# Batched transformer stack: four small attentions, two wide attentions, three MLPs

A Trainium2 kernel in raw Bass, and a series of changes to it. Each change is traced through the code, then its result is given.

The kernel runs a fixed sequence of stages over B = 4 batch items: attentions (`a0`, `a2`, the context attention `2c`, `a3`), two wide attentions with a learned key over G1 = 4 head groups, three MLPs, and a normalisation between them. The sync engine issues the loads and the final stores, the tensor engine does matmuls and transposes into eight PSUM banks, the scalar engine does exponentials, GELU and copies, the vector engine does maxima, sums and residual adds on `x_rows`, and Pool raises `ms` to the power -0.5 into `rstd`. Buffers such as `kvT`, `g_qkv`, `probs` and `z` are reused from turn to turn and from stage to stage. All order between engines comes from semaphores that only count up. A `Tally` per stage turns a name, a turn and a step into a threshold, starting from the counts that earlier stages left in `base`.

## The inputs

The reference program's inputs, by name, type and shape:

~~~text
x: float32 [4, 256, 256]
ctx_2048: float32 [4, 256, 256]
mask_BxS2_ik0: int32 [4, 256]
mask_1x1xSxS2_fc1: float32 [1, 1, 256, 256]
mask_Bx1xSxS2_ff1: float32 [4, 1, 256, 256]
mask_Bx1xSxS2_ff0: float32 [4, 1, 256, 256]
L0_xattn_q_w: float32 [256, 256]
L0_xattn_q_b: float32 [256]
L0_xattn_kv_w: float32 [256, 512]
L0_xattn_kv_b: float32 [512]
L0_xattn_out_w: float32 [256, 256]
L0_xattn_out_b: float32 [256]
L0_xattn_postnorm_w: float32 [256]
L0_xattn_mlp_w1: float32 [256, 1024]
L0_xattn_mlp_b1: float32 [1024]
L0_xattn_mlp_w2: float32 [1024, 256]
L0_xattn_mlp_b2: float32 [256]
L1_xattn_ln1_scale: float32 [256]
L1_xattn_ln1_offset: float32 [256]
L1_xattn_wq1: float32 [256, 2048]
L1_xattn_bq1: float32 [2048]
L1_xattn_wk1: float32 [256, 2048]
L1_xattn_bk1: float32 [2048]
L1_xattn_wv1: float32 [256, 2048]
L1_xattn_bv1: float32 [2048]
L1_xattn_wo1: float32 [2048, 256]
L1_xattn_bo1: float32 [256]
L1_xattn_bias_k1: float32 [1, 1, 16, 128]
L1_xattn_bias_v1: float32 [1, 1, 16, 128]
L1_xattn_ln2_scale: float32 [256]
L1_xattn_ln2_offset: float32 [256]
L1_xattn_wq2: float32 [256, 2048]
L1_xattn_bq2: float32 [2048]
L1_xattn_wk2: float32 [256, 2048]
L1_xattn_bk2: float32 [2048]
L1_xattn_wv2: float32 [256, 2048]
L1_xattn_bv2: float32 [2048]
L1_xattn_wo2: float32 [2048, 256]
L1_xattn_bo2: float32 [256]
L1_xattn_bias_k2: float32 [1, 1, 16, 128]
L1_xattn_bias_v2: float32 [1, 1, 16, 128]
L1_xattn_ln_mlp_scale: float32 [256]
L1_xattn_ln_mlp_offset: float32 [256]
L1_xattn_w_fc1: float32 [256, 1024]
L1_xattn_b_fc1: float32 [1024]
L1_xattn_w_fc2: float32 [1024, 256]
L1_xattn_b_fc2: float32 [256]
L2_xattn_ln1_s: float32 [256]
L2_xattn_ln1_b: float32 [256]
L2_xattn_w_qkv: float32 [256, 768]
L2_xattn_b_qkv: float32 [768]
L2_xattn_w_ao: float32 [256, 256]
L2_xattn_b_ao: float32 [256]
L2_xattn_ln2_s: float32 [256]
L2_xattn_ln2_b: float32 [256]
L2_xattn_w_q: float32 [256, 256]
L2_xattn_b_q: float32 [256]
L2_xattn_w_kv: float32 [256, 512]
L2_xattn_b_kv: float32 [512]
L2_xattn_w_co: float32 [256, 256]
L2_xattn_b_co: float32 [256]
L2_xattn_ln3_s: float32 [256]
L2_xattn_ln3_b: float32 [256]
L2_xattn_w1: float32 [256, 1024]
L2_xattn_b1: float32 [1024]
L2_xattn_w2: float32 [1024, 256]
L2_xattn_b2: float32 [256]
L3_xattn_Wq: float32 [256, 256]
L3_xattn_bq: float32 [256]
L3_xattn_Wk: float32 [256, 64]
L3_xattn_bk: float32 [64]
L3_xattn_Wv: float32 [256, 64]
L3_xattn_bv: float32 [64]
L3_xattn_Wo: float32 [256, 256]
L3_xattn_bo: float32 [256]
L3_xattn_gamma: float32 [256]
L3_xattn_beta: float32 [256]
~~~

## The kernel

This version passes the check below. Parts that the changes do not touch are left out, as marked.

~~~python
from contextlib import ExitStack
import concourse.bass as bass
from concourse import mybir
ALU = mybir.AluOpType
ACT = mybir.ActivationFunctionType
AX = mybir.AxisListType
F32 = mybir.dt.float32
I32 = mybir.dt.int32
P = 128
B = 4
T = 256
D = 256
KT = D // P
QT = T // P
F = 4 * D
FT = F // P
SLOT = 32
QUAD = P // SLOT
BIG = -1.0e30
LOWEST = -3.0e38
G1, H1 = 4, 4
K1 = T + 1
COLS = ["q0", "k0", "b10", "post", "ln1s", "ln1o", "ln2s", "ln2o", "lnms", "lnmo", "b11",
        "l2s1", "l2b1", "q2", "k2", "l2s2", "l2b2", "q2c", "k2c", "l2s3", "l2b3", "b12", "q3", "k3",
        "bq1", "bk1", "key1", "bq2", "bk2", "key2"]
WIDTHS = dict.fromkeys(COLS, KT) | dict.fromkeys(["b10", "b11", "b12"], FT) | {"k3": 1} | dict.fromkeys(
    ["bq1", "bk1", "key1", "bq2", "bk2", "key2"], G1 * H1)
ROWS = ["v0", "o0", "m0", "o1", "o2", "m1", "v2", "o2s", "v2c", "o2c", "m2", "v3", "o3", "gamma", "beta"]
COL_AT = {n: sum(WIDTHS[m] for m in COLS[:i]) for i, n in enumerate(COLS)}
NCOL = sum(WIDTHS.values())
class Tally:
    def __init__(self, base, per):
        self.base, self.per = {n: base.get(n, 0) for n in per}, per
    def at(self, name, turn, k=0):
        return turn * self.per[name] + (self.base[name] + k)
    def since(self, name, turn, k):
        return self.at(name, turn, max(k, 0))
def small(name, **k):
    wide = dict(name=name, heads=16, dh=16, kv=KT, kinds="mult", qcol="q" + name, kcol="k" + name,
                head=lambda h: (h // 8, h % 8, h // 8, h), ktiles=2, marks="m16", vheads=16)
    return wide | k
SMALL = [
    small("0", kv=4, kinds="add", scale=1.0 / 16, vrow="v0", orow="o0", w=0, first="x"),
    small("2", scale=0.25, vrow="v2", orow="o2s", w=1, self_kv=True),
    small("2c", scale=0.25, vrow="v2c", orow="o2c", w=0),
    small("3", heads=32, dh=8, kinds="add", scale=8.0 ** -0.5, vrow="v3", orow="o3", w=1, marks="m8",
          vheads=8, ktiles=1,
          head=lambda h: (h % 4 // 2, h % 2 * 8 + h // 4, 0, h // 4)),
]
def build(nc, a):
    ctx = ExitStack()
    with ctx:
        def sb(name, shape, dt=F32):
            return ctx.enter_context(nc.sbuf_tensor(name, shape, dt))
        sems = {}
        def sem(name):
            if name not in sems:
                sems[name] = ctx.enter_context(nc.semaphore(name))
            return sems[name]
        bank = [ctx.enter_context(nc.psum_tensor(f"bank{i}", [P, 512], F32)) for i in range(8)]
# ... lines 61 to 92 left out
        pT1 = sb("pT1", [P, 2, QT, T])
        oT1 = sb("oT1", [P, H1, T])
        stats1 = sb("stats1", [P, 2, 4, QT])
        p_key = sb("p_key", [P, B * QT, G1 * H1])
        p_keyT = sb("p_keyT", [G1 * H1, T])
        p_key_b = sb("p_key_b", [P, QT, G1 * H1])
        key_out = sb("key_out", [G1 * H1, D])
        h1T = pT[:, 0:2, :, :].rearrange("p a t q -> p (a t) q")
        z = sb("z", [P, QT, D])
        bn = sb("bn", [P, QT, 6])
        mv = sb("mv", [P, QT, 2])
        ms = sb("ms", [P, QT])
        rstd = sb("rstd", [P, QT])
        def col(name, i):
            return cols[:, COL_AT[name] + i:COL_AT[name] + i + 1]
        def row(name):
            return rows[:, ROWS.index(name), :]
        def row2(name):
            return rows[:, ROWS.index(name):ROWS.index(name) + 1, :].to_broadcast([P, QT, D])
        base = {}
        N_SETUP = 3
        def stage(turns, per):
            t = Tally(base, per)
            for n, v in per.items():
                base[n] = base.get(n, 0) + turns * v
            return t
        def small_stage(c):
            nq, nh = c["heads"] // QUAD, c["heads"]
            return stage(B, dict(
                a_loaded={"0": 32, "2": 0, "2c": 16, "3": 16}[c["name"]], a_maskin=0 if c["name"] == "2" else 16,
                a_kv=int("self_kv" in c), a_mask=1, a_proj=5 if c["kv"] == 4 else 3, a_qout=KT,
                a_kout=c["ktiles"], a_vout=c["kv"], a_qone=nh, a_scores=nh,
                a_masked=nh if c["kinds"] == "mult" else 0, a_max=nh, a_negmax=nh, a_exp=nh, a_recip=nh,
                a_probs=nh, a_t=nh, a_tout=nh, a_pv=nq, a_oout=nq, a_y=1, a_resid=1, a_yout=1))
        def norm_stage(kind):
            n, turned = int(kind != "raw"), int(kind != "last")
            return stage(B, dict(l_bn=n, l_mv=n, l_ms=n, l_eps=n, l_rstd=n, l_z=1, l_t=turned, l_h=turned,
                                 l_gam=1 - turned, l_out=1 - turned, l_store=16 * (1 - turned)))
        def mlp_stage():
            return stage(B, dict(m_h=FT, m_gelu=FT, m_y=1, m_resid=1, m_out=1))
        def wide_stage():
            return stage(G1 * B, dict(b_loaded=16, b_proj=6, b_kq=4, b_v=2, b_scores=2 * H1, b_rmax=2 * H1, b_negmax=H1,
                                      b_exp=2 * H1, b_recip=H1, b_probs=H1, b_t=H1, b_tout=H1, b_pv=H1,
                                      b_oout=H1, b_y=1, b_yout=1))
        def group_stage():
            return stage(G1, dict(c_qkv=16, c_bv=16, c_o=32, c_key=1, c_keyout=1))
        def key_stage():
            return stage(B, dict(d_copy=1, d_t=1, d_tout=1, d_y=1, d_yout=1))
        S = {}
        S["a0"] = small_stage(SMALL[0])
        S["l0"] = norm_stage("rms")
        S["m0"] = mlp_stage()
# ... lines 145 to 156 left out
        S["m2"] = mlp_stage()
        S["l3t"] = norm_stage("raw")
        S["a3"] = small_stage(SMALL[3])
        S["l3"] = norm_stage("last")
        def end(st, name, turns=B):
            return S[st].base[name] + turns * S[st].per[name]
        block = ctx.enter_context(nc.Block())
        @block.sync
        def _(sp):
            def load(dst, src, name):
                sp.dma_start(dst, src).then_inc(sem(name), 16)
            load(ident[:, :], a["ident"], "s_const")
            load(marks["m16"][:, :], a["m16"], "s_const")
            load(marks["m8"][:, :], a["m8"], "s_const")
            load(cols[:, :], a["cols"], "s_const")
            load(hT[:, :, :, :], a["xT"].rearrange("b p k t -> p b k t"), "s_const")
            load(w_qkv[0][:, :, :, :], a["w_0"], "s_w0")
            load(w_o[0][:, :, :], a["wo_0"], "s_w0")
            load(rows[:, :, :].rearrange("p r d -> p (r d)"), a["rows"].to_broadcast([P, len(ROWS) * D]), "s_const")
            load(x_rows[:, :, :], a["x"], "s_const")
            def mlp_weights(n):
                load(w_m1[:, :, :], a[f"w1_{n}"], "s_wm")
                load(w_m2[:, :, :], a[f"w2_{n}"], "s_wm")
            def small_loads(c):
                st = S["a" + c["name"]]
                with sp.Fori(0, B) as b:
                    if "self_kv" not in c:
                        sp.wait_ge(sem("a_proj"), st.at("a_proj", b))
                        load(kvT[:, :, 0:T], a["ctxT"][b], "a_loaded")
                    if c["name"] == "0":
                        load(kvT[:, :, T:2 * T], a["xT"][b], "a_loaded")
                        sp.wait_ge(sem("a_mask"), st.at("a_mask", b))
                        load(mask_i[:, :], a["mask"][b].to_broadcast([P, T]), "a_maskin")
                    elif c["name"] != "2":
                        sp.wait_ge(sem("a_max"), st.at("a_max", b))
                        load(mask_m[:, :], a["mask_" + c["name"]][b], "a_maskin")
            mlp_weights(0)
            small_loads(SMALL[0])
            sp.wait_ge(sem("a_proj"), end("a0", "a_proj"))
            for j in (1, 2):
                gs, bs = S[f"g1{j}"], S[f"b1{j}"]
                with sp.Fori(0, G1) as g:
                    sp.wait_ge(sem("b_proj"), bs.at("b_proj", g * B))
                    load(g_qkv[:, :, :, :], a[f"g{j}"][g], "c_qkv")
                    load(kvT[:, :, 0:T], a["ctxT"][0], "b_loaded")
                    sp.wait_ge(sem("b_v"), bs.at("b_v", g * B))
                    load(g_bv[:, :], a[f"gbv{j}"][g].to_broadcast([P, H1 * P]), "c_bv")
                    sp.wait_ge(sem("c_key"), gs.at("c_key", g))
                    load(g_o[:, :, :], a[f"go{j}"][g], "c_o")
                    load(g_key_v[:, :, :], a[f"gkey{j}"][g], "c_o")
                    with sp.Fori(1, B) as b:
                        sp.wait_ge(sem("b_proj"), bs.at("b_proj", g * B + b))
                        load(kvT[:, :, 0:T], a["ctxT"][b], "b_loaded")
                if j == 1:
                    sp.wait_ge(sem("m_y"), end("m0", "m_y"))
                    mlp_weights(1)
                    load(w_qkv[1][:, :, :, :], a["w_2"], "s_w1")
                    load(w_o[1][:, 0:4, :], a["wo_2"], "s_w1")
                    sp.wait_ge(sem("a_y"), end("a0", "a_y"))
                    load(w_qkv[0][:, :, :, :], a["w_2c"], "s_w0")
                    load(w_o[0][:, :, :], a["wo_2c"], "s_w0")
            sp.wait_ge(sem("a_max"), end("a0", "a_max"))
            load(mask_m[:, :], a["mask_2"], "s_m2")
            small_loads(SMALL[1])
            sp.wait_ge(sem("m_y"), end("m1", "m_y"))
            mlp_weights(2)
            sp.wait_ge(sem("a_y"), end("a2", "a_y"))
            load(w_qkv[1][:, :, :, :], a["w_3"], "s_w1")
            load(w_o[1][:, :, :], a["wo_3"], "s_w1")
            small_loads(SMALL[2])
            small_loads(SMALL[3])
            st = S["l3"]
            with sp.Fori(0, B) as b:
                sp.wait_ge(sem("l_out"), st.at("l_out", b, 1))
                sp.dma_start(a["out"][b], z[:, :, :]).then_inc(sem("l_store"), 16)
            sp.wait_ge(sem("l_store"), end("l3", "l_store"))
        @block.tensor
        def _(pe):
            mm = nc.tensor.matmul
            def norm(name):
                st = S[name]
                with pe.Fori(0, B) as b:
                    pe.wait_ge(sem("l_z"), st.at("l_z", b, 1))
                    pe.wait_ge(sem("l_h"), st.at("l_h", b))
                    for q in range(QT):
                        for k in range(KT):
                            last = nc.tensor.transpose(bank[0][:, k * T + q * P:k * T + (q + 1) * P],
                                                       z[:, q, k * P:(k + 1) * P], ident[:, :])
                    last.then_inc(sem("l_t"), 1)
            def attention(c, wn):
# ... lines 247 to 251 left out
                with pe.Fori(0, B) as b:
# ... lines 253 to 256 left out
                    else:
                        pe.wait_ge(sem("a_loaded"), st.at("a_loaded", b, st.per["a_loaded"]))
                    for i in range(KT):
                        for k in range(KT):
                            last = mm(bank[0][:, i * T:(i + 1) * T], w[:, 0, k, i * P:(i + 1) * P],
                                      hT[:, b, k, :], start=(k == 0), stop=(k == KT - 1))
                    last.then_inc(sem("a_proj"), 1)
                    n = 1
                    for i in range(c["ktiles"]):
# ... lines 266 to 272 left out
                        if nkv == 4 or i == c["ktiles"] - 1:
                            last.then_inc(sem("a_proj"), 1)
                            n += 1
                    for t in range(nkv):
# ... lines 277 to 280 left out
                        if t % 2:
                            last.then_inc(sem("a_proj"), 1)
                    def scores(h):
                        pe.wait_ge(sem("a_qone"), st.at("a_qone", b, h + 1))
                        kt_ = c["head"](h)[2]
                        if h == 0:
                            pe.wait_ge(sem("a_kout"), st.at("a_kout", b, st.per["a_kout"]))
                            pe.wait_ge(sem("a_vout"), st.at("a_vout", b, st.per["a_vout"]))
                        lag = 2 if nkv == 4 else 4
                        if h >= lag:
                            free = "a_masked" if c["kinds"] == "mult" else "a_max"
                            pe.wait_ge(sem(free), st.at(free, b, h - lag + 1))
                        for q in range(QT):
                            out = bank[h % 2 * 2 + q][:, :] if nkv == 4 else bank[h % 4][:, q * T:(q + 1) * T]
                            last = mm(out, q_one[:, h % 4, q * P:(q + 1) * P], kT[:, kt_, 0:nkv * P],
                                      start=True, stop=True)
                        last.then_inc(sem("a_scores"), 1)
                    def transposes(h):
# ... lines 299 to 307 left out
                    def outputs(g):
                        pe.wait_ge(sem("a_tout"), st.at("a_tout", b, QUAD * (g + 1)))
                        pe.wait_ge(sem("a_oout"), st.since("a_oout", b, g))
                        for t in range(nkv):
                            for j in range(QUAD):
                                h = QUAD * g + j
                                last = mm(bank[6][SLOT * j:SLOT * (j + 1), 0:T],
                                          v_sb[:, t, c["head"](h)[3], :], pT[:, h % 6, t, :],
                                          start=(t == 0), stop=(t == nkv - 1), skip_group_check=True)
                        last.then_inc(sem("a_pv"), 1)
                    for i in range(nh + 4):
# ... lines 319 to 331 left out
            def mlp(n):
                st = S[f"m{n}"]
                pe.wait_ge(sem("s_wm"), 32 * (n + 1))
                with pe.Fori(0, B) as b:
                    for f in range(FT + 2):
                        if f < FT:
                            pe.wait_ge(sem("m_gelu"), st.since("m_gelu", b, f - 3))
                            for k in range(KT):
                                last = mm(bank[f % 4][:, 0:T], w_m1[:, k, f * P:(f + 1) * P],
                                          hT[:, b, k, :], start=(k == 0), stop=(k == KT - 1))
                            last.then_inc(sem("m_h"), 1)
                        if f >= 2:
                            if f == 2:
                                pe.wait_ge(sem("m_out"), st.at("m_out", b))
                            pe.wait_ge(sem("m_gelu"), st.at("m_gelu", b, f - 1))
                            for q in range(QT):
                                last = mm(bank[6 + q][:, 0:D], h1T[:, f - 2, q * P:(q + 1) * P],
                                          w_m2[:, f - 2, :], start=(f == 2), stop=(f == FT + 1))
                    last.then_inc(sem("m_y"), 1)
            def wide(j):
                gs, st = S[f"g1{j}"], S[f"b1{j}"]
                with pe.Fori(0, G1) as g:
                    with pe.Fori(0, B) as b:
                        u = g * B + b
                        pe.wait_ge(sem("c_qkv"), gs.at("c_qkv", g, 16))
                        pe.wait_ge(sem("b_loaded"), st.at("b_loaded", u, 16))
                        def kq(h):
                            i = [0, 3, 4, 5][h]
                            out = bank[2 + i % 2]
                            if h == 0:
                                pe.wait_ge(sem("b_kq"), st.at("b_kq", u))
                                pe.wait_ge(sem("b_v"), st.at("b_v", u))
                            elif h == 1:
                                pe.wait_ge(sem("b_v"), st.at("b_v", u, 1))
                            elif h == 2:
                                pe.wait_ge(sem("b_v"), st.at("b_v", u, 2))
                            else:
                                pe.wait_ge(sem("b_kq"), st.at("b_kq", u, 2))
                            for k in range(KT):
                                mm(out[:, 0:T], g_qkv[:, 1, k, h * P:(h + 1) * P], kvT[:, k, 0:T],
                                   start=(k == 0), stop=(k == KT - 1))
                            for k in range(KT):
                                last = mm(out[:, T:2 * T], g_qkv[:, 0, k, h * P:(h + 1) * P], hT[:, b, k, :],
                                          start=(k == 0), stop=(k == KT - 1))
                            last.then_inc(sem("b_proj"), 1)
                        def values(t):
                            if t == 1:
                                pe.wait_ge(sem("b_kq"), st.at("b_kq", u, 1))
                            for k in range(KT):
                                last = mm(bank[3 - t][:, :], kvT[:, k, t * P:(t + 1) * P], g_qkv[:, 2, k, :],
                                          start=(k == 0), stop=(k == KT - 1))
                            last.then_inc(sem("b_proj"), 1)
                        def scores(h):
                            pe.wait_ge(sem("b_kq"), st.at("b_kq", u, h + 1))
                            for q in range(QT):
                                pe.wait_ge(sem("b_exp"), st.since("b_exp", u, 2 * (h - 1) + q + 1))
                                mm(bank[q][:, 0:K1], qT1[:, h % 2, q * P:(q + 1) * P], kT1[:, h % 2, :],
                                   start=True, stop=True).then_inc(sem("b_scores"), 1)
                        def transposes(h):
                            pe.wait_ge(sem("b_probs"), st.at("b_probs", u, h + 1))
# ... lines 392 to 406 left out
                        def project(h):
                            pe.wait_ge(sem("b_oout"), st.at("b_oout", u, h + 1))
                            if h == 0:
                                pe.wait_ge(sem("b_yout"), st.at("b_yout", u))
                                pe.wait_ge(sem("c_keyout"), gs.at("c_keyout", g))
                                pe.wait_ge(sem("c_o"), gs.at("c_o", g, 32))
                            for q in range(QT):
                                last = mm(bank[[5, 7][q]][:, 0:D], oT1[:, h, q * P:(q + 1) * P], g_o[:, h, :],
# ... lines 415 to 444 left out
            def learned_key(j):
                st = S[f"d1{j}"]
                pe.wait_ge(sem("c_keyout"), end(f"g1{j}", "c_keyout", G1))
                pe.wait_ge(sem("b_yout"), end(f"b1{j}", "b_yout", G1 * B))
                with pe.Fori(0, B) as b:
                    pe.wait_ge(sem("d_copy"), st.at("d_copy", b, 1))
# ... lines 451 to 456 left out
                    for q in range(QT):
                        last = mm(bank[7][:, q * D:(q + 1) * D], p_keyT[:, q * P:(q + 1) * P], key_out[:, :],
                                  start=True, stop=True)
                    last.then_inc(sem("d_y"), 1)
            pe.wait_ge(sem("s_const"), 112)
            attention(SMALL[0], 32)
            norm("l0")
            pe.wait_ge(sem("l_h"), end("l0", "l_h"))
            mlp(0)
            for j in (1, 2):
                norm(f"l1{j}")
                pe.wait_ge(sem("l_h"), end(f"l1{j}", "l_h"))
                wide(j)
                learned_key(j)
            norm("l1m")
            pe.wait_ge(sem("l_h"), end("l1m", "l_h"))
            mlp(1)
            norm("l21")
            pe.wait_ge(sem("l_h"), end("l21", "l_h"))
            attention(SMALL[1], 32)
            norm("l22")
            pe.wait_ge(sem("l_h"), end("l22", "l_h"))
            attention(SMALL[2], 64)
            norm("l23")
            pe.wait_ge(sem("l_h"), end("l23", "l_h"))
            mlp(2)
            norm("l3t")
            pe.wait_ge(sem("l_h"), end("l3t", "l_h"))
            attention(SMALL[3], 64)
        @block.scalar
        def _(act):
            def norm(name, scale=None, offset=None):
                st = S[name]
                with act.Fori(0, B) as b:
                    act.wait_ge(sem("l_t"), st.at("l_t", b, 1))
                    for k in range(KT):
                        last = nc.scalar.activation(hT[:, b, k, :], bank[0][:, k * T:(k + 1) * T], ACT.Identity,
                                                    bias=col(offset, k) if offset else 0.0,
                                                    scale=col(scale, k) if scale else 1.0)
                    last.then_inc(sem("l_h"), 1)
            def attention(c):
                st = S["a" + c["name"]]
                nh, nkv = c["heads"], c["kv"]
                with act.Fori(0, B) as b:
                    for i in range(c["ktiles"]):
                        act.wait_ge(sem("a_proj"), st.at("a_proj", b, 2 + i if nkv == 4 else 2))
                        if i == 0:
                            act.wait_ge(sem("a_scores"), st.at("a_scores", b))
                        src = bank[1 + i][:, :] if nkv == 4 else bank[1][:, i * T:(i + 1) * T]
                        nc.scalar.activation(kT[:, i, 0:nkv * P], src, ACT.Identity,
                                             bias=col(c["kcol"], i)).then_inc(sem("a_kout"), 1)
                    for i in range(nh + 2):
                        if i < nh:
                            act.wait_ge(sem("a_negmax"), st.at("a_negmax", b, i + 1))
                            for q in range(QT):
                                s = probs[:, i % 3, q, 0:nkv * P]
                                last = nc.scalar.activation(s, s, ACT.Exp, bias=stats[:, i % 3, 1, q:q + 1],
                                                            scale=c["scale"], accum_out=stats[:, i % 3, 2, q:q + 1])
                            last.then_inc(sem("a_exp"), 1)
                        if i >= 2:
                            h = i - 2
                            act.wait_ge(sem("a_t"), st.at("a_t", b, h + 1))
                            act.wait_ge(sem("a_pv"), st.since("a_pv", b, (h - 6) // QUAD + 1))
                            for t in range(0, nkv, 2):
                                tb = bank[4 + t // 2] if nkv == 4 else bank[4 + h % 2]
                                last = nc.scalar.activation(pT[:, h % 6, t:t + 2, :].rearrange("p t q -> p (t q)"),
                                                            tb[:, :], ACT.Copy)
                            last.then_inc(sem("a_tout"), 1)
            def mlp(n, gelu):
                st = S[f"m{n}"]
                with act.Fori(0, B) as b:
                    act.wait_ge(sem("m_y"), st.at("m_y", b))
                    for f in range(FT):
                        act.wait_ge(sem("m_h"), st.at("m_h", b, f + 1))
                        nc.scalar.activation(h1T[:, f, :], bank[f % 4][:, 0:T], gelu,
                                             bias=col(f"b1{n}", f)).then_inc(sem("m_gelu"), 1)
            def wide(j):
                st = S[f"b1{j}"]
                scale = P ** -0.5
                with act.Fori(0, G1) as g:
                    with act.Fori(0, B) as b:
                        u = g * B + b
                        def kq(h):
                            i = [0, 3, 4, 5][h]
                            act.wait_ge(sem("b_proj"), st.at("b_proj", u, i + 1))
                            act.wait_ge(sem("b_scores"), st.since("b_scores", u, 2 * (h - 1)))
                            src = bank[2 + i % 2]
                            nc.scalar.activation(kT1[:, h % 2, 0:T], src[:, 0:T], ACT.Identity,
                                                 bias=cols[:, bass.ds(g * H1 + (COL_AT[f"bk{j}"] + h), 1)])
                            nc.scalar.activation(kT1[:, h % 2, T:K1], cols[:, bass.ds(g * H1 + (COL_AT[f"key{j}"] + h), 1)],
                                                 ACT.Copy)
                            nc.scalar.activation(qT1[:, h % 2, :], src[:, T:2 * T], ACT.Identity,
                                                 bias=cols[:, bass.ds(g * H1 + (COL_AT[f"bq{j}"] + h), 1)])\
                                .then_inc(sem("b_kq"), 1)
                        def exps(h):
                            act.wait_ge(sem("b_t"), st.since("b_t", u, h - 1))
                            act.wait_ge(sem("b_negmax"), st.at("b_negmax", u, h + 1))
                            for q in range(QT):
                                nc.scalar.activation(probs1[:, h % 2, q, :], bank[q][:, 0:K1], ACT.Exp,
                                                     bias=stats1[:, h % 2, 1, q:q + 1], scale=scale,
                                                     accum_out=stats1[:, h % 2, 2, q:q + 1]).then_inc(sem("b_exp"), 1)
                        def turned(h):
                            act.wait_ge(sem("b_t"), st.at("b_t", u, h + 1))
                            act.wait_ge(sem("b_pv"), st.since("b_pv", u, h - 1))
                            nc.scalar.activation(pT1[:, h % 2, :, :].rearrange("p t q -> p (t q)"), bank[4][:, :],
                                                 ACT.Copy).then_inc(sem("b_tout"), 1)
                        kq(0)
                        exps(0)
                        kq(1)
                        exps(1)
                        turned(0)
                        kq(2)
                        exps(2)
                        turned(1)
                        kq(3)
                        exps(3)
                        turned(2)
                        turned(3)
            def learned_key(j):
                st = S[f"d1{j}"]
                with act.Fori(0, B) as b:
                    act.wait_ge(sem("d_t"), st.at("d_t", b, 1))
                    act.wait_ge(sem("d_y"), st.at("d_y", b))
                    nc.scalar.activation(p_keyT[:, :], bank[4][0:G1 * H1, 0:T], ACT.Copy).then_inc(sem("d_tout"), 1)
            act.wait_ge(sem("s_const"), 112)
            attention(SMALL[0])
            norm("l0", "post")
            mlp(0, ACT.Gelu_apprx_tanh)
            for j in (1, 2):
                norm(f"l1{j}", f"ln{j}s", f"ln{j}o")
                wide(j)
                learned_key(j)
            norm("l1m", "lnms", "lnmo")
            mlp(1, ACT.Gelu)
            norm("l21", "l2s1", "l2b1")
            attention(SMALL[1])
            norm("l22", "l2s2", "l2b2")
            attention(SMALL[2])
            norm("l23", "l2s3", "l2b3")
            mlp(2, ACT.Gelu_apprx_tanh)
            norm("l3t")
            attention(SMALL[3])
        def plain_wait(dve):
            dve.sem_inc(sem("e_step"), 1)
        @block.vector
        def _(dve):
            v = nc.vector
            def norm(name, kind, src, eps=0.0):
                st = S[name]
                with dve.Fori(0, B) as b:
                    xs = src[:, bass.ds(b * QT, QT), :]
                    if kind == "last":
                        dve.wait_ge(sem("l_store"), st.at("l_store", b))
                    else:
                        dve.wait_ge(sem("l_t"), st.at("l_t", b))
                    if kind == "raw":
                        v.tensor_copy(z[:, :, :], xs).then_inc(sem("l_z"), 1)
                        continue_ = True
                    else:
                        continue_ = False
                    if not continue_:
                        for q in range(QT):
                            last = v.bn_stats(bn[:, q, :], src[:, b * QT + q, :])
                        last.then_inc(sem("l_bn"), 1)
                        dve.wait_ge(sem("l_bn"), st.at("l_bn", b, 1))
                        plain_wait(dve)
                        for q in range(QT):
                            last = v.bn_aggr(mv[:, q, :], bn[:, q, :])
                        last.then_inc(sem("l_mv"), 1)
                        dve.wait_ge(sem("l_mv"), st.at("l_mv", b, 1))
                        if kind == "rms":
                            v.tensor_tensor(ms[:, :], mv[:, :, 0], mv[:, :, 0], ALU.mult).then_inc(sem("l_ms"), 1)
                            dve.wait_ge(sem("l_ms"), st.at("l_ms", b, 1))
                            v.scalar_tensor_tensor(ms[:, :], ms[:, :], eps, mv[:, :, 1], ALU.add, ALU.add)\
                                .then_inc(sem("l_eps"), 1)
                        else:
                            v.tensor_scalar(ms[:, :], mv[:, :, 1], eps, None, ALU.add).then_inc(sem("l_eps"), 1)
                            dve.sem_inc(sem("l_ms"), 1)
                        dve.wait_ge(sem("l_rstd"), st.at("l_rstd", b, 1))
                        for q in range(QT):
                            xq = src[:, b * QT + q, :]
                            if kind == "rms":
                                last = v.tensor_scalar(z[:, q, :], xq, rstd[:, q:q + 1], None, ALU.mult)
                            else:
                                last = v.tensor_scalar(z[:, q, :], xq, mv[:, q, 0:1], rstd[:, q:q + 1],
                                                       ALU.subtract, ALU.mult)
                        last.then_inc(sem("l_z"), 1)
                        if kind == "last":
                            dve.wait_ge(sem("l_z"), st.at("l_z", b, 1))
                            v.tensor_tensor(z[:, :, :], z[:, :, :], row2("gamma"), ALU.mult).then_inc(sem("l_gam"), 1)
                            dve.wait_ge(sem("l_gam"), st.at("l_gam", b, 1))
                            v.tensor_tensor(z[:, :, :], z[:, :, :], row2("beta"), ALU.add).then_inc(sem("l_out"), 1)
            def attention(c, dst):
# ... lines 650 to 656 left out
                with dve.Fori(0, B) as b:
                    xs = x_rows[:, bass.ds(b * QT, QT), :]
                    ys = dst[:, bass.ds(b * QT, QT), :]
                    if "self_kv" in c:
                        dve.wait_ge(sem("a_proj"), st.at("a_proj", b))
                        v.tensor_copy(kvT[:, :, 0:T], hT[:, b, :, :]).then_inc(sem("a_kv"), 1)
                    if st.per["a_maskin"]:
                        dve.wait_ge(sem("a_maskin"), st.at("a_maskin", b, 16))
                    if c["name"] == "0":
# ... lines 666 to 671 left out
                    ins.then_inc(sem("a_mask"), 1)
                    dve.wait_ge(sem("a_proj"), st.at("a_proj", b, 1))
                    for i in range(KT):
                        v.tensor_scalar(qT[:, i, :], bank[0][:, i * T:(i + 1) * T], col(c["qcol"], i), None,
# ... lines 676 to 686 left out
                    for t in range(nkv):
                        if t % 2 == 0:
                            dve.wait_ge(sem("a_proj"), st.at("a_proj", b, st.per["a_proj"] - nkv // 2 + t // 2 + 1))
                        vw = c["vheads"] * dh
                        v.tensor_tensor(
                            v_sb[:, t, 0:c["vheads"], 0:dh],
                            [bank[3], bank[7]][t // 2][:, t % 2 * T:t % 2 * T + vw].rearrange("p (h d) -> p h d", d=dh),
                            row(c["vrow"])[:, 0:vw].rearrange("p (h d) -> p h d", d=dh),
                            ALU.add).then_inc(sem("a_vout"), 1)
                    v.tensor_tensor(ys, xs, row2(c["orow"]), ALU.add).then_inc(sem("a_resid"), 1)
                    def maxima(h):
                        dve.wait_ge(sem("a_scores"), st.at("a_scores", b, h + 1))
                        if h == 0:
                            dve.wait_ge(sem("a_mask"), st.at("a_mask", b, 1))
                        if h >= 3:
                            dve.wait_ge(sem("a_t"), st.at("a_t", b, h - 2))
                        if c["kinds"] == "mult":
                            v.tensor_tensor(probs[:, h % 3, :, 0:T],
                                            bank[h % 4][:, :].rearrange("p (q t) -> p q t", q=QT),
                                            mask_m[:, :].rearrange("p (q t) -> p q t", q=QT),
                                            ALU.mult).then_inc(sem("a_masked"), 1)
                            dve.wait_ge(sem("a_masked"), st.at("a_masked", b, h + 1))
                        plain_wait(dve)
                        for q in range(QT):
                            if nkv == 4:
                                src, add = bank[h % 2 * 2 + q][:, :], mask_a[:, :]
                            else:
                                src, add = bank[h % 4][:, q * T:(q + 1) * T], mask_a[:, q * T:(q + 1) * T]
                            if c["kinds"] == "mult":
                                src = probs[:, h % 3, q, 0:T]
                            last = v.tensor_tensor_reduce(probs[:, h % 3, q, 0:nkv * P], src, add, 1.0, LOWEST,
                                                          ALU.add, ALU.max, stats[:, h % 3, 0, q:q + 1])
                        last.then_inc(sem("a_max"), 1)
                        dve.wait_ge(sem("a_max"), st.at("a_max", b, h + 1))
                        v.tensor_scalar(stats[:, h % 3, 1, :], stats[:, h % 3, 0, :], -c["scale"], None,
                                        ALU.mult).then_inc(sem("a_negmax"), 1)
                    def normalise(h):
                        dve.wait_ge(sem("a_exp"), st.at("a_exp", b, h + 1))
                        v.reciprocal(stats[:, h % 3, 3, :], stats[:, h % 3, 2, :]).then_inc(sem("a_recip"), 1)
                        dve.wait_ge(sem("a_recip"), st.at("a_recip", b, h + 1))
                        for q in range(QT):
                            s = probs[:, h % 3, q, 0:nkv * P]
                            last = v.tensor_scalar(s, s, stats[:, h % 3, 3, q:q + 1], None, ALU.mult)
                        last.then_inc(sem("a_probs"), 1)
                    def outputs(g):
                        dve.wait_ge(sem("a_pv"), st.at("a_pv", b, g + 1))
                        if g == 0:
                            dve.wait_ge(sem("a_y"), st.at("a_y", b))
                        v.tensor_copy(oT[:, g, :], bank[6][:, 0:T]).then_inc(sem("a_oout"), 1)
# ... lines 736 to 748 left out
            def mlp(n):
                st = S[f"m{n}"]
                with dve.Fori(0, B) as b:
                    xs = x_rows[:, bass.ds(b * QT, QT), :]
                    v.tensor_tensor(xs, xs, row2(f"m{n}"), ALU.add).then_inc(sem("m_resid"), 1)
                    dve.wait_ge(sem("m_resid"), st.at("m_resid", b, 1))
                    dve.wait_ge(sem("m_y"), st.at("m_y", b, 1))
                    for q in range(QT):
                        xq = x_rows[:, b * QT + q, :]
                        last = v.tensor_tensor(xq, bank[6 + q][:, 0:D], xq, ALU.add)
                    last.then_inc(sem("m_out"), 1)
            def wide(j):
                gs, st = S[f"g1{j}"], S[f"b1{j}"]
                v.memset(key_out[:, :], 0.0).then_inc(sem("e_bias"), 1)
                for q in range(B * QT):
                    last = v.tensor_tensor(x_rows[:, q, :], x_rows[:, q, :], row(f"o{j}"), ALU.add)
                last.then_inc(sem("e_bias"), 1)
                dve.wait_ge(sem("e_bias"), 2 * j)
                scale = P ** -0.5
                with dve.Fori(0, G1) as g:
                    with dve.Fori(0, B) as b:
                        u = g * B + b
                        def values(t):
                            dve.wait_ge(sem("b_proj"), st.at("b_proj", u, 2 + t))
                            dve.wait_ge(sem("b_pv"), st.at("b_pv", u))
                            dve.wait_ge(sem("c_bv"), gs.at("c_bv", g, 16))
                            v.tensor_tensor(v1[:, t, :], bank[3 - t][:, :], g_bv[:, :], ALU.add).then_inc(sem("b_v"), 1)
                        def maxima(h):
                            for q in range(QT):
                                dve.wait_ge(sem("b_scores"), st.at("b_scores", u, 2 * h + q + 1))
                                v.tensor_reduce(stats1[:, h % 2, 0, q:q + 1], bank[q][:, 0:K1], AX.X,
                                                ALU.max).then_inc(sem("b_rmax"), 1)
                            dve.wait_ge(sem("b_rmax"), st.at("b_rmax", u, 2 * h + 2))
                            v.tensor_scalar(stats1[:, h % 2, 1, :], stats1[:, h % 2, 0, :], -scale, None,
                                            ALU.mult).then_inc(sem("b_negmax"), 1)
                        def normalise(h):
                            dve.wait_ge(sem("b_exp"), st.at("b_exp", u, 2 * h + 2))
                            v.reciprocal(stats1[:, h % 2, 3, :], stats1[:, h % 2, 2, :]).then_inc(sem("b_recip"), 1)
                            dve.wait_ge(sem("b_recip"), st.at("b_recip", u, h + 1))
                            for q in range(QT):
                                s = probs1[:, h % 2, q, :]
                                last = v.tensor_scalar(s, s, stats1[:, h % 2, 3, q:q + 1], None, ALU.mult)
                            last.then_inc(sem("b_probs"), 1)
                            dve.wait_ge(sem("b_probs"), st.at("b_probs", u, h + 1))
                            for q in range(QT):
                                v.tensor_copy(p_key[:, b * QT + q, bass.ds(g * H1 + h, 1)],
# ... lines 795 to 818 left out
                        last.then_inc(sem("b_yout"), 1)
                    dve.wait_ge(sem("c_key"), gs.at("c_key", g, 1))
                    v.tensor_tensor(key_out[:, :], bank[7][0:G1 * H1, 0:D], key_out[:, :],
                                    ALU.add).then_inc(sem("c_keyout"), 1)
# ... lines 823 to 851 left out
        def _(pool):
            nc.gpsimd.memset(half[:, :], -0.5).then_inc(sem("s_half"), 1)
            pool.wait_ge(sem("s_half"), 1)
            for name in ("l0", "l11", "l12", "l1m", "l21", "l22", "l23", "l3"):
                st = S[name]
                with pool.Fori(0, B) as b:
                    pool.wait_ge(sem("l_eps"), st.at("l_eps", b, 1))
                    nc.gpsimd.tensor_tensor(rstd[:, :], ms[:, :], half[:, :], ALU.pow).then_inc(sem("l_rstd"), 1)
def _layouts(i):
    import numpy as np
    def tiles(w):
        return w.reshape(w.shape[0] // P, P, w.shape[1]).transpose(1, 0, 2)
    def turned(x):
        return x.reshape(B, T, KT, P).transpose(0, 3, 2, 1)
    def vec(v):
        return v.reshape(-1, P).T
    def slots(wo, dh):
        n = wo.shape[0] // dh
        out = np.zeros((n, SLOT, D), wo.dtype)
        out[:, :dh] = wo.reshape(n, dh, D)
        return tiles(out.reshape(n * SLOT, D))
    def qkv(q, k, v):
        return np.stack([tiles(q), tiles(k), tiles(v)], 1)
# ... lines 875 to 883 left out
    def rows2(m):
        return m.reshape(-1, QT, P, T).transpose(0, 2, 1, 3).reshape(-1, P, QT * T)
# ... lines 886 to 932 left out
def kernel(**inputs):
    import concourse.bacc as _bacc
    from concourse.bass_utils import run_bass_kernel_spmd as _run
    nc = _bacc.Bacc("TRN2", target_bir_lowering=False, num_devices=1)
    arrays, a = {}, {}
    for name, v in _layouts(inputs).items():
        arrays[f"in_{name}"] = v
        a[name] = nc.dram_tensor(f"in_{name}", v.shape, mybir.dt.from_np(v.dtype), kind="ExternalInput").ap()
    a["out"] = nc.dram_tensor("out_dram", (B, P, QT, D), F32, kind="ExternalOutput").ap()
# ... lines 942 to 945 left out
~~~

## The check

Each version is built for the chip and then run in the instruction-level simulator with its race detector on. The run must end, and the outputs must be finite and agree with the reference within bounds. A version can fail by a data race (a PSUM bank conflict among them), a semaphore race, a deadlock, NaN or inf, wrong values, a read of memory that it has not written, or a refusal by the build. The simulator fills memory that was never written with NaN and refuses most reads of bytes that still belong to an earlier tile.

## Change 1, to the kernel above

This one passes the check and is taken as given; a later change starts from it.

~~~diff
--- before.py
+++ after.py
@@ -611,10 +611,7 @@
                         dve.wait_ge(sem("l_t"), st.at("l_t", b))
                     if kind == "raw":
                         v.tensor_copy(z[:, :, :], xs).then_inc(sem("l_z"), 1)
-                        continue_ = True
                     else:
-                        continue_ = False
-                    if not continue_:
                         for q in range(QT):
                             last = v.bn_stats(bn[:, q, :], src[:, b * QT + q, :])
                         last.then_inc(sem("l_bn"), 1)
~~~

## Change 2, to the kernel above

~~~diff
--- before.py
+++ after.py
@@ -192,7 +192,6 @@
                         load(mask_m[:, :], a["mask_" + c["name"]][b], "a_maskin")
             mlp_weights(0)
             small_loads(SMALL[0])
-            sp.wait_ge(sem("a_proj"), end("a0", "a_proj"))
             for j in (1, 2):
                 gs, bs = S[f"g1{j}"], S[f"b1{j}"]
                 with sp.Fori(0, G1) as g:
~~~

The change removes the sync engine's wait for `end("a0", "a_proj")` between `small_loads(SMALL[0])` and the loop over `j`. Two things are to be checked: whether `g_qkv` can take its first load without overwriting bytes that stage `a0` still needs, and whether the last `a0` turn has finished with `kvT` before the first `b_loaded` load writes it.

`load(g_qkv[:, :, :, :], a[f"g{j}"][g], "c_qkv")` fills a buffer that `kq` and `values` read in the tensor engine's `wide`, which is called after `attention(SMALL[0], 32)`. The weight loads for `a0` go to `w_qkv[0]` and `w_o[0]`. The first load of `g_qkv` takes nothing from `a0`.

`kvT` is shared. In the last `a0` turn, b = 3, the sync engine waits for `a_proj` >= 15 and issues the `ctxT[3]` load into `kvT[:, :, 0:T]`. Those 15 counts come from turns 0 to 2, and turn 2 had waited for `a_loaded` >= 96, so they say nothing about this load. Next comes `a_mask` >= 3, a vector count of turn 2. Then `bs.at("b_proj", g * B)` is 0 and passes at once, and the `ctxT[0]` load into the same columns is issued.

The Trainium skill's page "DMA: Bandwidth & Descriptors" states that a later DMA of one queue may finish its write before an earlier one, and that only the completion semaphore orders them. No wait on this path covers the `ctxT[3]` load, so the two writes to `kvT` race.

Verdict: it fails with a data race.

Result: the version failed with a data race.

~~~text
RaceCondition: Single-core race (core 0)
WRITE(kvT) without proper synchronization with prior op WRITE(kvT) that updates a_loaded to 112, but this WRITE only waited on a_loaded >= 96. Both are SDMA packets (numbered per (queue, engine) ring, over the whole run, in the order their producers registered them): prior is packets on HWDGE queue of SP (qSPDynamicHW) engines 0,1,2,3,4,5,6,7,8,9,10,11,12,13,14,15 (#20 on engine 0); current is packets on HWDGE queue of SP (qSPDynamicHW) engines 0,1,2,3,4,5,6,7,8,9,10,11,12,13,14,15 (#24 on engine 0): same ring (engine 0), but no packet from #20 up to (not including) #24 carries DMB or WB, and  [cut]
[cut]
~~~

## Change 3, to the kernel above

~~~diff
--- before.py
+++ after.py
@@ -351,9 +351,9 @@
             def wide(j):
                 gs, st = S[f"g1{j}"], S[f"b1{j}"]
                 with pe.Fori(0, G1) as g:
+                    pe.wait_ge(sem("c_qkv"), gs.at("c_qkv", g, 16))
                     with pe.Fori(0, B) as b:
                         u = g * B + b
-                        pe.wait_ge(sem("c_qkv"), gs.at("c_qkv", g, 16))
                         pe.wait_ge(sem("b_loaded"), st.at("b_loaded", u, 16))
                         def kq(h):
                             i = [0, 3, 4, 5][h]
@@ -596,8 +596,6 @@
             mlp(2, ACT.Gelu_apprx_tanh)
             norm("l3t")
             attention(SMALL[3])
-        def plain_wait(dve):
-            dve.sem_inc(sem("e_step"), 1)
         @block.vector
         def _(dve):
             v = nc.vector
@@ -619,7 +617,6 @@
                             last = v.bn_stats(bn[:, q, :], src[:, b * QT + q, :])
                         last.then_inc(sem("l_bn"), 1)
                         dve.wait_ge(sem("l_bn"), st.at("l_bn", b, 1))
-                        plain_wait(dve)
                         for q in range(QT):
                             last = v.bn_aggr(mv[:, q, :], bn[:, q, :])
                         last.then_inc(sem("l_mv"), 1)
@@ -706,7 +703,6 @@
                                             mask_m[:, :].rearrange("p (q t) -> p q t", q=QT),
                                             ALU.mult).then_inc(sem("a_masked"), 1)
                             dve.wait_ge(sem("a_masked"), st.at("a_masked", b, h + 1))
-                        plain_wait(dve)
                         for q in range(QT):
                             if nkv == 4:
                                 src, add = bank[h % 2 * 2 + q][:, :], mask_a[:, :]
@@ -766,12 +762,12 @@
                 dve.wait_ge(sem("e_bias"), 2 * j)
                 scale = P ** -0.5
                 with dve.Fori(0, G1) as g:
+                    dve.wait_ge(sem("c_bv"), gs.at("c_bv", g, 16))
                     with dve.Fori(0, B) as b:
                         u = g * B + b
                         def values(t):
                             dve.wait_ge(sem("b_proj"), st.at("b_proj", u, 2 + t))
                             dve.wait_ge(sem("b_pv"), st.at("b_pv", u))
-                            dve.wait_ge(sem("c_bv"), gs.at("c_bv", g, 16))
                             v.tensor_tensor(v1[:, t, :], bank[3 - t][:, :], g_bv[:, :], ALU.add).then_inc(sem("b_v"), 1)
                         def maxima(h):
                             for q in range(QT):
~~~

The change moves the `c_qkv` and `c_bv` waits in `wide` from the inner loop to the loop over `g`, and deletes `plain_wait` with its calls. Two things are to be checked: whether one wait per `g` covers every read of `g_qkv` and `g_bv` in the `B` turns, and whether no wait or ordering on the vector engine depends on the increments of `e_step`.

The threshold `gs.at("c_qkv", g, 16)` depends on `g` alone, and the sync engine loads `g_qkv` once per `g`. The next load waits for `b_proj` to rise by 24: four `kq` and two `values` in each of four turns. Matmuls complete in program order, so every read of the group is over by then. `g_bv` is reloaded after `b_v` has risen by 8, and those increments sit on the adds that read it. The earlier `c_bv` wait closes no circle, because the load for group g asks for `b_proj` and `b_v` counts of earlier groups only. One wait per `g` covers all four turns.

The body of `plain_wait` is `dve.sem_inc(sem("e_step"), 1)`, which holds nothing back. The six stage dictionaries contain no `e_step`, so `Tally` can form no threshold for it, and no printed line waits for it. At the call in `norm`, the `l_bn` wait orders `bn_aggr` after `bn_stats`. In `maxima`, the waits for `a_scores`, `a_mask` at h = 0 and, for `"mult"`, `a_masked` stand ahead of the reduction. All of them remain, so every order is kept.

Verdict: it passes the check.

Result: the version passed the check.

## Change 4, on top of change 1

~~~diff
--- before.py
+++ after.py
@@ -30,7 +30,7 @@
 NCOL = sum(WIDTHS.values())
 class Tally:
     def __init__(self, base, per):
-        self.base, self.per = {n: base.get(n, 0) for n in per}, per
+        self.base, self.per = {n: base.get(n, 1) for n in per}, per
     def at(self, name, turn, k=0):
         return turn * self.per[name] + (self.base[name] + k)
     def since(self, name, turn, k):
@@ -114,7 +114,7 @@
         def stage(turns, per):
             t = Tally(base, per)
             for n, v in per.items():
-                base[n] = base.get(n, 0) + turns * v
+                base[n] = base.get(n, 1) + turns * v
             return t
         def small_stage(c):
             nq, nh = c["heads"] // QUAD, c["heads"]
@@ -174,6 +174,8 @@
             load(w_o[0][:, :, :], a["wo_0"], "s_w0")
             load(rows[:, :, :].rearrange("p r d -> p (r d)"), a["rows"].to_broadcast([P, len(ROWS) * D]), "s_const")
             load(x_rows[:, :, :], a["x"], "s_const")
+            for name in sorted(base):
+                sp.sem_inc(sem(name), 1)
             def mlp_weights(n):
                 load(w_m1[:, :, :], a[f"w1_{n}"], "s_wm")
                 load(w_m2[:, :, :], a[f"w2_{n}"], "s_wm")
~~~

The change starts the counts in `Tally` and `stage` at 1 instead of 0, and makes the sync engine add 1 to every semaphore named in `base`. Two things are to be checked: whether every name counted from 1 receives exactly one `sp.sem_inc`, and whether each wait implies the same completions wherever that increment falls among those of other engines and of DMAs.

`stage` makes a `Tally` and writes `base[n]` for every name in `per`, zeros included. All stages are built ahead of `nc.Block()`, so `sorted(base)` gives each counted name once, and each receives one `sp.sem_inc`. The first stage of a name has `Tally.base` 1 and leaves 1 + turns * v. Later stages find the entry, so the default enters once and `at`, `since` and `end` all rise by exactly 1. Literal waits such as `s_const` 112, `s_half` 1 and `e_bias` 2 * j are on names outside the dictionaries and keep their counts.

A wait that asked for T now asks for T + 1. The sync engine supplies one of these, so at least T come from engines or DMAs, whenever its increment falls. Its increments precede its first wait, so they hang on no other engine, and a wait for 0 that became 1 is always met.

The stage DMAs are issued from the same queue after the increments. For `c_qkv` the threshold is 17, which takes all 16 counts of the load. No wait becomes looser, and none becomes unreachable.

Verdict: it passes the check.

Result: the version passed the check.

## Change 5, on top of change 4

~~~diff
--- before.py
+++ after.py
@@ -110,11 +110,10 @@
         def row2(name):
             return rows[:, ROWS.index(name):ROWS.index(name) + 1, :].to_broadcast([P, QT, D])
         base = {}
-        N_SETUP = 3
         def stage(turns, per):
             t = Tally(base, per)
             for n, v in per.items():
-                base[n] = base.get(n, 1) + turns * v
+                base[n] = base.get(n, 0) + turns * v
             return t
         def small_stage(c):
             nq, nh = c["heads"] // QUAD, c["heads"]
~~~

The change sets the default in `stage`'s update of `base` to 0, leaves the default in `Tally.__init__` at 1, and deletes `N_SETUP`. Two things are to be checked: whether each later stage's `Tally.base` equals the count its semaphores hold when that stage begins, the `sp.sem_inc` included, and whether no remaining line reads `N_SETUP`.

`Tally.__init__` starts the first stage of a name at 1, which matches the one `sp.sem_inc`. `stage` then stores 0 + turns * v. For `l_eps`, `l0` has four turns, with thresholds 2 to 5, and the semaphore ends at 5, while `base["l_eps"]` is 4. The next norm stage starts from 4, so each later wait for `l_eps` asks for one completion too few.

Pool goes from `l0` to `l11`, where its first wait is `l_eps` >= 4 + 0 + 1 = 5. Turn 3 of `l0` has already met it, so the next `pow` writes `rstd` directly after turn 3's. Before that fifth count the vector engine had last waited for `l_rstd` in turn 2, so the count covers Pool's turn 2 and not its turn 3. The Trainium skill's page "GPSIMD Engine Reference" states that completion does not hold back the next Pool instruction, so no wait orders the two writes of `rstd`. The values suffer too: the vector engine's `l_rstd` wait in `l11` is also 5 and passes on `l0`'s result.

The printed setup waits carry the literal 112, so deleting `N_SETUP = 3` moves none of them. The race on `rstd` decides.

Verdict: it fails with a data race.

Result: the version failed with a data race.

~~~text
RaceCondition: Single-core race (core 0)
WRITE(rstd) without proper synchronization with prior op WRITE(rstd) which is Pool instruction #13, but this WRITE is only synchronized with Pool instructions through #11.
Prior Instruction I-6924 :  PL TensorTensor wait:S[l_eps]>=R[Pool_tmp_6921] out=[dt.float32@rstd_set:[[2, 128], [1, 2]]] in=[dt.float32@ms_set:[[2, 128], [1, 2]], dt.float32@half_set:[[2, 128], [1, 2]]] op=AluOpType.pow  update:S[l_rstd]++1
Current Instruction I-6935 :  PL TensorTensor wait:S[l_eps]>=R[Pool_tmp_6932] out=[dt.float32@rstd_set:[[2, 128], [1, 2]]] in=[dt.float32@ms_set:[[2, 128], [1, 2]], dt.float32@half_set:[[2, 128], [1, 2]]] op=AluOpType.pow  update:S[l_rstd]++1
~~~
